# A change to a kernel

A Trainium2 kernel in raw Bass. Each change is traced through the code before it is run; then its result is given, and at the end why.

## The inputs

From the reference program:

~~~python
kernel_name = 'mk_sandwich_d1_jaxref_r4_6f48b5'
~~~

The reference program's inputs, by name, type and shape:

~~~text
L0_attn_x: float32 [4, 1024, 256]
L0_attn_w1: float32 [256, 256]
L0_attn_w2: float32 [256, 256]
L0_attn_w3: float32 [256, 256]
L0_attn_conv_w: float32 [256, 1, 3]
L0_attn_conv_b: float32 [256]
L0_attn_A_w: float32 [512, 256]
L0_attn_A_b: float32 [512]
L0_attn_B_w: float32 [512, 256]
L0_attn_B_b: float32 [512]
L0_attn_C_w: float32 [256, 512]
L0_attn_C_b: float32 [256]
L0_attn_D_w: float32 [256, 256]
L0_attn_D_b: float32 [256]
L0_attn_dl_w: float32 [512, 256]
L0_attn_dl_b: float32 [512]
L0_ffn_ln_gamma: float32 [256]
L0_ffn_ln_beta: float32 [256]
L0_ffn_router_w: float32 [256, 8]
L0_ffn_gate_up_w: float32 [8, 256, 2048]
L0_ffn_down_w: float32 [8, 1024, 256]
L0_ffn_shared_gate_up_w: float32 [256, 512]
L0_ffn_shared_down_w: float32 [256, 256]
~~~

## The kernel

This version passes the check below. Parts that the changes do not touch are left out, as marked.

~~~python
import concourse.bass as bass
from concourse import mybir
from contextlib import ExitStack
F32 = mybir.dt.float32
F32R = mybir.dt.float32r
I32 = mybir.dt.int32
ALU = mybir.AluOpType
ACT = mybir.ActivationFunctionType
AX = mybir.AxisListType
P = 128
B, L, D, H = 4, 1024, 256, 512
E, F, FS, K = 8, 1024, 256, 2
T = B * L
DC, HC, FC, SC = D // P, H // P, F // P, FS // P
HALF = 512
HT = HALF // P
LT = L // P
TT = T // P
# ... lines 19 to 23 left out
DD_AT = C_AT + HC * D
W_COLS = DD_AT + DC * D
W1_AT, W2_AT, W3_AT = 0, DC * D, 2 * DC * D
RT_AT = 3 * DC * D
F_COLS = RT_AT + DC * E
SGU_AT, SDN_AT = 0, DC * 2 * FS
S_COLS = SDN_AT + SC * D
V_CW, V_CB = 0, 3 * DC
V_AB = V_CB + DC
V_BB, V_DLB = V_AB + HC, V_AB + 2 * HC
V_CDB = V_DLB + HC
V_G, V_BE = V_CDB + 2 * DC, V_CDB + 3 * DC
V_COLS = V_BE + DC
G = 256
GT = G // P
NG = (T * K + E * (G - 1)) // G
CW = 4 * P + D
MAXG = T // G + 1
CAP = T + G
WB = E * FC // B
def split_weights(nc, weights, full, consts, w_hi, w_lo, w_full, vec, ident, zeros, ones, neg_half, neg_one, eps, tables):
    with ExitStack() as ctx:
        raw = ctx.enter_context(nc.sbuf_tensor("raw_w", [P, W_COLS], F32))
        loaded = [ctx.enter_context(nc.semaphore(f"prep_loaded{i}")) for i in range(len(weights))]
        vec_loaded = ctx.enter_context(nc.semaphore("vec_loaded"))
        full_loaded = ctx.enter_context(nc.semaphore("full_loaded"))
# ... lines 50 to 70 left out
        def _(act):
            for n, (r, hi, lo, at, src, chunks) in enumerate(parts):
                cols = chunks * src.shape[1]
                act.wait_ge(loaded[n], 16)
                nc.scalar.activation(hi[:, at:at + cols], r[:, at:at + cols], ACT.Copy).then_inc(hi_ready, 1)
# ... lines 76 to 89 left out
        def _(pool):
            nc.gpsimd.memset(ident[:, :], 0.0).then_inc(made, 1)
            pool.wait_ge(made, 1)
            nc.gpsimd.affine_select(out=ident[:, :], in_=ident[:, :], compare_op=ALU.not_equal, fill=1.0,
# ... lines 94 to 102 left out
def mixer(nc, x, w_e, w_s, xs_dram, x1_dram, n_dram, pick, val, slot_f, fill, w_hi, w_lo, w_full, vec, ident, zeros, ones, neg_half, neg_one, eps):
    with ExitStack() as ctx:
        def sb(name, shape, dt=F32):
            return ctx.enter_context(nc.sbuf_tensor(name, shape, dt))
        def sem(name):
            return ctx.enter_context(nc.semaphore(name))
        x_in = sb("x_in", [P, LT, D])
# ... lines 110 to 120 left out
        h_hi = [sb(f"h_hi{i}", [P, HC, HALF], F32R) for i in range(2)]
        h_lo = [sb(f"h_lo{i}", [P, HC, HALF], F32R) for i in range(2)]
        s = sb("s", [P, DC, HALF])
# ... lines 124 to 130 stand in the diff
        ve = sb("ve", [P, LT])
        rs = sb("rs", [P, LT])
        nm = sb("nm", [P, LT])
# ... lines 134 to 142 left out
        nm4 = sb("nm4", [P, HT])
# ... lines 144 to 150 left out
        run_sum = sb("run_sum", [P, E, HT])
        count = sb("count", [P, E])
        offset = sb("offset", [P, E])
        before = sb("before", [P, P])
        slot_half = sb("slot_half", [P, HT, K])
        slot_now = sb("slot_now", [P, HT, K], I32)
        e_raw = sb("e_raw", [P, 2, CW])
        e_high = sb("e_high", [P, 2, CW])
        banks = [ctx.enter_context(nc.psum_tensor(f"bank{i}", [P, HALF], F32)) for i in range(8)]
        x_loaded = sem("x_loaded")
        xr_loaded = sem("xr_loaded")
        x1_stored, n_stored, scattered = sem("x1_stored"), sem("n_stored"), sem("scattered")
        stats_seen, sp_seen = sem("stats_seen"), sem("sp_seen")
        a_order, d_order, start_made = sem("a_order"), sem("d_order"), sem("start_made")
        pool_a, pool_d = sem("pool_a"), sem("pool_d")
        mv_ready, rs_ready, xn_ready = sem("mv_ready"), sem("rs_ready"), sem("xn_ready")
        t1_done, xt_ready = sem("t1_done"), sem("xt_ready")
# ... lines 168 to 177 left out
        mv2_ready, rs2_ready, yn_ready = sem("mv2_ready"), sem("rs2_ready"), sem("yn_ready")
        x1_ready, mv3_ready, rs4_ready, n2_ready = sem("x1_ready"), sem("mv3_ready"), sem("rs4_ready"), sem("n2_ready")
        t2_done, xnt_ready, logits_done = sem("t2_done"), sem("xnt_ready"), sem("logits_done")
        shifted, probs_exp, counted = sem("shifted"), sem("probs_exp"), sem("counted")
        counts_done, route_steps, slots_ready = sem("counts_done"), sem("route_steps"), sem("slots_ready")
        e_raw_loaded = [sem(f"e_raw_loaded{i}") for i in range(2)]
        e_stored = [sem(f"e_split_stored{i}") for i in range(2)]
        e_hi_made, e_lo_made = sem("e_hi_made"), sem("e_lo_made")
        pool_seen, before_set, before_made = sem("pool_seen"), sem("before_set"), sem("before_made")
        block = ctx.enter_context(nc.Block())
        y_n = g[:, :, :].rearrange("p c l -> p (c l)").rearrange("p (t d) -> p t d", d=D)
        LINKS = 20 + 2 * K
# ... lines 190 to 192 left out
        counts = banks[5][:, HT * E:(HT + 2) * E]
        ORDER = {
            "tensor":
                "a2 d0.4' d1.11'' d1.0' d1.1' d1.2' d0.7' a3 d0.8' d0.9' d1.4' dl0 dl1 d0.11' dl2 dl3 "
                "b0 b1 dl4 b2 dl5 d1.7' b3 dl6 b4 d1.8' d0.0 b5 d0.1 dl7 b6 d0.2 b7 d1.9'",
            "scalar":
                "a1 abar7' w13' hi6' w14' hi7' d1.10'' w15' a2 d0.6' w0 d1.1' d0.16' w1 a3 d1.2' d0.7' w2 a4 d0.8' w3 "
                "a5 w4 d0.10' w5 exp0 ln0 exp1 ln1 d1.6' w6 exp2 exp3 w7 abar0 ln2 abar1 w8 d1.16' hi0 ln3 exp4 abar2 w9 "
                "hi1 abar3 ln4 exp5 hi2 w10 d1.7' exp6 hi3 ln5 ln6 w11 abar4 abar5 d1.8' w12 d0.1 exp7 hi4 abar6 hi5 "
                "ln7 d0.2",
            "vector":
                "a0 w12' cap7' scan6' da7' w13' d0.3' scan7' w14' d1.10'' d1.11'' w15' d0.5' d1.12'' d0.6' w0 w1 d1.3' "
# ... lines 205 to 212 stand in the diff
            for word in ORDER[name].split():
                stage = word.rstrip("'")
# ... lines 215 to 232 left out
            with eng.Fori(lags, B) as b:
                turn(b, 0, lags)
            for b in range(B, B + lags):
                turn(b, b - B + 1, lags)
# ... lines 237 to 239 left out
        def _(sp):
            def load_x(b):
                sp.dma_start(x_in[:, :, :], x[b, :, :].rearrange("(t p) d -> p t d", p=P)).then_inc(x_loaded, 16)
            def passed(semaphore, value):
                sp.wait_ge(semaphore, value)
                sp.sem_inc(sp_seen, 1)
            def rows_of(half):
                return slice(half * HALF, (half + 1) * HALF)
            def load_xr(b, half):
                k = b * 2 + half
                passed(x1_stored, k * 16 + 16)
                passed(n2_ready, k + 1)
                sp.dma_start(xr[:, :, :], x[b, rows_of(half), :].rearrange("(t p) d -> p t d", p=P)).then_inc(xr_loaded, 16)
            def store_x1(b, half):
                passed(x1_ready, b * 2 + half + 1)
# ... lines 255 to 261 stand in the diff
                sp.wait_ge(e_lo_made, b * WB + n + 1)
                to = w_s[b * 2 + n // FC, n % FC, :, :]
                sp.dma_start(to[:, 0:CW], e_high[:, n % 2, :]).then_inc(e_stored[n % 2], 16)
                sp.dma_start(to[:, CW:2 * CW], e_raw[:, n % 2, :]).then_inc(e_stored[n % 2], 16)
                if isinstance(b, int) and b * WB + n == B * WB - 1:
                    return
                if not (isinstance(b, int) and b * WB + n == 0):
                    sp.wait_ge(e_stored[(n + 1) % 2], b * (WB // 2 * 32) + (n + 1) // 2 * 32)
                load_raw(b + (n + 1) // WB, (n + 1) % WB)
            load_x(0)
            load_raw(0, 0)
            for n in range(6):
                next_chunk(0, n)
            passed(t1_done, 4)
            load_x(1)
            for n in range(6, 12):
                next_chunk(0, n)
# ... lines 279 to 297 left out
            with sp.Fori(1, B - 1) as b:
                batch_dmas(b, False)
            batch_dmas(B - 1, True)
            load_xr(B - 1, 0)
            for n in range(12, 16):
                next_chunk(B - 1, n)
            store_x1(B - 1, 0)
            store_n(B - 1, 0)
            load_xr(B - 1, 1)
            store_x1(B - 1, 1)
            store_n(B - 1, 1)
            sp.wait_ge(x1_stored, 16 + 32 * B)
            sp.wait_ge(n_stored, 16 + 32 * B)
            for i in range(2):
                sp.wait_ge(e_stored[i], 32 * B * WB // 2)
        @block.tensor
        def _(pe):
            def product(out, hi, lo, x_hi, x_lo, first, last):
                nc.tensor.matmul(out, hi, x_hi, start=first, stop=False)
                nc.tensor.matmul(out, hi, x_lo, start=False, stop=False)
                return nc.tensor.matmul(out, lo, x_hi, start=False, stop=last)
            def full(out, w, x, first, last):
                return nc.tensor.matmul(out, w, x, start=first, stop=last)
            def a_stage(b, a):
                if a == 2:
                    pe.wait_ge(xn_ready, b + 1)
                    pe.wait_ge(bx_ready, b * NU + 2)
                    for n in range(4):
                        half, c = n // 2, n % 2
                        for t in range(HT):
                            i = nc.tensor.transpose(banks[n][:, t * P:(t + 1) * P],
                                                    x_in[:, half * HT + t, c * P:(c + 1) * P], ident[:, :])
                        i.then_inc(t1_done, 1)
                if a == 3:
                    for n in range(4):
# ... lines 333 to 335 left out
                        for c in range(DC):
                            i = full(banks[n][:, :], W(w_full, W1_AT, c, D, o * P), xt[:, c, cols], c == 0, c == DC - 1)
                        i.then_inc(u_done, 1)
            def dl_a(b, n):
# ... lines 340 to 344 left out
                for at, bank, done, free in ((DL_AT, n % 2, dl_done, delta_ready), (A_AT, 2 + n % 2, a_done, da_ready)):
                    pe.wait_ge(free, b * NU + n + 1)
                    for c in range(DC):
                        i = product(banks[bank][:, :], W(w_hi, at, c, H, j * P), W(w_lo, at, c, H, j * P),
                                    xs_hi[:, c, cols], xs_lo[:, c, cols], c == 0, c == DC - 1)
                    i.then_inc(done, 1)
            def b_unit(b, n):
# ... lines 352 to 354 left out
                for c in range(DC):
                    i = product(banks[4][:, :], W(w_hi, B_AT, c, H, j * P), W(w_lo, B_AT, c, H, j * P),
# ... lines 357 to 363 left out
            def d_stage(k, half, d):
                if d in (0, 1):
# ... lines 366 to 369 left out
                    out = banks[6 + o][:, :]
                    for c in range(DC):
                        product(out, W(w_hi, DD_AT, c, D, o * P), W(w_lo, DD_AT, c, D, o * P),
# ... lines 373 to 375 left out
                    for c in range(HC):
                        i = product(out, W(w_hi, C_AT, c, D, o * P), W(w_lo, C_AT, c, D, o * P),
                                    h_hi[half][:, c, :], h_lo[half][:, c, :], False, c == HC - 1)
                    i.then_inc(s_done, 1)
                if d == 2:
                    pe.wait_ge(s_ready, 2 * k + 2)
                    for o in range(DC):
                        for c in range(DC):
                            i = full(banks[6 + o][:, :], W(w_full, W2_AT, c, D, o * P), s[:, c, :], c == 0, c == DC - 1)
                        i.then_inc(g_done, 1)
                if d == 4:
                    pe.wait_ge(z_ready, k + 1)
                    for t in range(HT):
                        at = (t % 2) * D
                        out = banks[6 + t // 2][:, at:at + D]
                        toks = slice(t * P, (t + 1) * P)
                        for c in range(DC):
                            full(out, g[:, c, toks], W(w_full, W3_AT, c, D, 0, D), c == 0, False)
                        for c in range(DC):
                            part = banks[6 + t // 2][:, at + c * P:at + (c + 1) * P]
                            i = full(part, s[:, c, toks], ident[:, :], False, c == DC - 1)
                        i.then_inc(w3_done, 1)
                if d in (7, 8):
                    c = d - 7
                    if c == 0:
                        pe.wait_ge(n2_ready, k + 2)
                        pe.wait_ge(slots_ready, k + 1)
# ... lines 403 to 409 stand in the diff
                    for t in range(HT):
                        toks = slice(t * P, (t + 1) * P)
                        for c in range(DC):
                            i = full(banks[5][:, t * E:(t + 1) * E], xnt[:, c, toks], W(w_full, RT_AT, c, E, 0, E),
                                     c == 0, c == DC - 1)
                    i.then_inc(logits_done, 1)
                if d == 11:
                    pe.wait_ge(counted, k + 1)
                    if isinstance(k, int) and k == 0:
# ... lines 419 to 423 left out
        def _(act):
# ... lines 425 to 429 left out
            def a_stage(b, a):
                if a == 1:
                    act.wait_ge(rs_ready, b + 1)
                    for t in range(LT):
                        i = nc.scalar.activation(x_in[:, t, :], x_in[:, t, :], ACT.Identity, bias=nm[:, t:t + 1],
                                                 scale=rs[:, t:t + 1])
                    i.then_inc(xn_ready, 1)
                if a == 2:
                    if not (isinstance(b, int) and b == 0):
                        act.wait_ge(xs_lo_ready, b)
                    for n in range(4):
                        half, c = n // 2, n % 2
                        act.wait_ge(t1_done, b * 4 + n + 1)
                        nc.scalar.activation(xt[:, c, half * HALF:(half + 1) * HALF], banks[n][:, :],
                                             ACT.Copy).then_inc(xt_ready, 1)
                if a == 3:
                    act.wait_ge(cv_ready, b * 2 + 2)
                    for n in range(4):
                        half, o = n // 2, n % 2
                        act.wait_ge(u_done, b * 4 + n + 1)
                        nc.scalar.activation(u[:, o, 1 + half * HALF:1 + (half + 1) * HALF],
                                             banks[n][:, :], ACT.Copy).then_inc(u_copied, 1)
                if a == 4:
                    for o in range(DC):
                        act.wait_ge(u_copied, b * 4 + 3 + o)
                        nc.scalar.activation(cv[:, o, :], u[:, o, 1:L + 1], ACT.Identity,
                                             bias=vec[:, V_CB + o:V_CB + o + 1],
                                             scale=vec[:, V_CW + 3 * o + 1:V_CW + 3 * o + 2]).then_inc(cv0_ready, 1)
                if a == 5:
# ... lines 459 to 462 left out
                    for o in range(DC):
                        act.wait_ge(silu_ready, b * 2 + o + 1)
                        nc.scalar.activation(xs_hi[:, o, :], cv[:, o, :], ACT.Copy).then_inc(xs_hi_ready, 1)
            def c_stage(b, kind, n):
                if kind != "hi":
                    take_table("exp_ln")
                if kind == "exp":
# ... lines 470 to 472 left out
                    nc.scalar.activation(delta[:, n % 2, :], banks[n % 2][:, :], ACT.Exp,
                                         bias=vec[:, V_DLB + j:V_DLB + j + 1]).then_inc(exp_ready, 1)
                if kind == "ln":
                    act.wait_ge(capped, b * NU + n + 1)
                    nc.scalar.activation(delta[:, n % 2, :], delta[:, n % 2, :], ACT.Ln, bias=1.0).then_inc(ln_ready, 1)
# ... lines 478 to 481 left out
                if kind == "hi":
                    half, j = UNITS[n]
                    act.wait_ge(h_ready, b * NU + n + 1)
                    nc.scalar.activation(h_hi[half][:, j, :], h[:, n % 2, :], ACT.Copy).then_inc(h_hi_ready, 1)
            def d_stage(k, half, d):
                if d == 1:
                    act.wait_ge(w3_done, k * 4 + 4)
                    for o in range(DC):
                        act.wait_ge(s_done, 2 * k + o + 3)
                        bank = banks[6 + o]
                        nc.scalar.activation(s[:, o, :], bank[:, :], ACT.Identity, bias=cdb[:, o:o + 1]).then_inc(s_ready, 1)
                if d == 2:
                    take_table("silu")
                    if not (isinstance(k, int) and k == 0):
                        act.wait_ge(x1_ready, k)
                    for o in range(DC):
                        act.wait_ge(g_done, 2 * k + o + 1)
                        nc.scalar.activation(g[:, o, :], banks[6 + o][:, :], ACT.Silu).then_inc(g_ready, 1)
                if d == 6:
                    act.wait_ge(rs2_ready, k + 1)
                    for t in range(HT):
                        i = nc.scalar.activation(y_n[:, t, :], banks[6 + t // 2][:, (t % 2) * D:(t % 2 + 1) * D],
                                                 ACT.Identity, bias=nm2[:, t:t + 1], scale=rs2[:, t:t + 1])
# ... lines 505 to 515 stand in the diff
                    c = d - 7
                    act.wait_ge(t2_done, 2 * k + c + 1)
                    nc.scalar.activation(xnt[:, c, :], banks[5][:, :], ACT.Identity,
                                         bias=vec[:, V_BE + c:V_BE + c + 1],
                                         scale=vec[:, V_G + c:V_G + c + 1]).then_inc(xnt_ready, 1)
                if d == 10:
                    take_table("exp_ln")
                    act.wait_ge(shifted, k + 1)
                    nc.scalar.activation(prob[:, :, :], prob[:, :, :], ACT.Exp).then_inc(probs_exp, 1)
            def w_stage(b, n):
                act.wait_ge(e_raw_loaded[n % 2], b * (WB // 2 * 16) + n // 2 * 16 + 16)
                nc.scalar.activation(e_high[:, n % 2, :].bitcast(F32R), e_raw[:, n % 2, :], ACT.Copy).then_inc(e_hi_made, 1)
            run(act, "scalar", a_stage, c_stage, d_stage, w_stage)
        @block.vector
        def _(dve):
            def moments(source, stats, out, n, order, count, ready):
                for t in range(n):
                    i = nc.vector.bn_stats(stats[:, t, :], source(t))
                i.then_inc(order, 1)
                dve.wait_ge(order, count)
                dve.sem_inc(stats_seen, 1)
# ... lines 537 to 556 left out
            def c_stage(b, kind, n):
# ... lines 558 to 561 left out
                if kind == "da":
                    dve.wait_ge(ln_ready, b * NU + n + 1)
                    nc.vector.scalar_tensor_tensor(out=delta[:, n % 2, :], in0=banks[n % 2][:, :],
# ... lines 565 to 568 left out
                    nc.vector.scalar_tensor_tensor(out=decay[:, n % 2, :], in0=banks[2 + n % 2][:, :],
                                                   scalar=vec[:, V_AB + j:V_AB + j + 1], in1=delta[:, n % 2, :],
                                                   op0=ALU.add, op1=ALU.mult).then_inc(da_ready, 1)
                if kind == "scan":
# ... lines 573 to 582 left out
                    nc.vector.scalar_tensor_tensor(out=bx[:, :], in0=banks[4][:, :],
# ... lines 584 to 589 left out
            def d_stage(k, half, d):
# ... lines 591 to 593 left out
                out = lambda t: banks[6 + t // 2][:, (t % 2) * D:(t % 2 + 1) * D]
# ... lines 595 to 597 left out
                if d == 6:
                    dve.wait_ge(yn_ready, k + 2)
                    dve.wait_ge(xr_loaded, k * 16 + 16)
                    nc.vector.tensor_tensor(xr[:, :, :], xr[:, :, :], y_n[:, :, :], ALU.add).then_inc(x1_ready, 1)
                    dve.wait_ge(x1_ready, k + 1)
                    moments(lambda t: xr[:, t, :], st2[:, HT:, :], mv2[:, HT:, :], HT, d_order, k * 2 + 2, mv3_ready)
                tiles = bass.ds(k * HT, HT)
# ... lines 605 to 609 left out
                if d == 10:
                    l = banks[5][:, 0:HT * E].rearrange("p (t e) -> p t e", e=E)
# ... lines 612 to 614 left out
                if d == 11:
# ... lines 616 to 619 left out
                    for m in range(K):
# ... lines 621 to 635 left out
                if d == 12:
# ... lines 637 to 641 left out
                    link(nc.vector.tensor_tensor(run_sum[:, :, :], run_sum[:, :, :],
                                                 offset[:, :].unsqueeze(2).to_broadcast([P, E, HT]), ALU.add), 19)
                    for m in range(K):
                        link(nc.vector.tensor_tensor(score[:, :, :], pick[m][:, tiles, :],
                                                     run_sum[:, :, :].rearrange("p e t -> p t e"), ALU.mult), 20 + 2 * m)
                        link(nc.vector.tensor_reduce(slot_half[:, :, m:m + 1], score[:, :, :], AX.X, ALU.add), 21 + 2 * m)
                    nc.vector.tensor_copy(slot_now[:, :, :], slot_half[:, :, :]).then_inc(slots_ready, 1)
                    nc.vector.tensor_copy(slot_f[:, tiles, :], slot_half[:, :, :])
            for pad in (0, L + 1):
                nc.vector.memset(u[:, :, pad:pad + 1], 0.0)
            nc.vector.tensor_tensor(cdb[:, :], vec[:, V_CDB:V_CDB + DC], vec[:, V_CDB + DC:V_CDB + 2 * DC],
                                    ALU.add).then_inc(start_made, 1)
# ... lines 654 to 658 left out
            dve.sem_inc(slots_ready, 1)
            dve.sem_inc(yn_ready, 1)
            dve.sem_inc(route_steps, 1)
            dve.sem_inc(delta_ready, 2)
            dve.sem_inc(da_ready, 2)
            dve.sem_inc(bx_ready, 2)
            dve.sem_inc(cv_ready, 2)
            dve.sem_inc(n2_ready, 1)
            def w_stage(b, n):
                dve.wait_ge(e_hi_made, b * WB + n + 1)
                nc.vector.tensor_tensor(e_raw[:, n % 2, :], e_raw[:, n % 2, :], e_high[:, n % 2, :],
                                        ALU.subtract).then_inc(e_lo_made, 1)
            run(dve, "vector", a_stage, c_stage, d_stage, w_stage)
        @block.gpsimd
        def _(pool):
            def chain(order, first, steps):
# ... lines 675 to 700 left out
            def d_stage(k, half, d):
# ... lines 702 to 707 left out
                if d == 6:
                    var = mv2[:, HT:2 * HT, 1]
                    pool.wait_ge(mv3_ready, k + 1)
                    chain(pool_d, k * 11 + 3, [(ve3[:, :], var, eps[:, 0:HT], ALU.add),
# ... lines 712 to 717 left out
                                              (nm4[:, :], mv2[:, HT:2 * HT, 0], rs4[:, :], ALU.mult),
                                              (nm4[:, :], nm4[:, :], neg_one[:, 0:HT], ALU.mult)]).then_inc(rs4_ready, 1)
                if d >= 12:
                    t = d - 12
                    if t == 0:
                        pool.wait_ge(slots_ready, k + 2)
                        pool.sem_inc(pool_seen, 1)
# ... lines 725 to 731 stand in the diff
                                    base=0, pattern=[[1, P]], channel_multiplier=-1).then_inc(before_made, 1)
            pool.sem_inc(h_lo_ready, 2)
            pool.sem_inc(s_done, 2)
            pool.sem_inc(w3_done, 4)
            pool.sem_inc(x1_stored, 16)
            pool.sem_inc(n_stored, 16)
            run(pool, "gpsimd", a_stage, c_stage, d_stage)
            pool.wait_ge(scattered, 2 * B * 16 * HT * K)
TC = 4
NC = TT // TC
def token_rows(dram):
    return dram.rearrange("b l d -> (b l) d").rearrange("(c t p) d -> c p t d", t=TC, p=P)
def plan(nc, shared, s_hi, s_lo, xs_dram, pick, val, slot_f, fill, slot, weight, group_expert, group_change, group_row, zeros, tables):
    with ExitStack() as ctx:
        def sb(name, shape, dt=F32):
            return ctx.enter_context(nc.sbuf_tensor(name, shape, dt))
        def sem(name):
            return ctx.enter_context(nc.semaphore(name))
        raw_s = sb("raw_s", [P, S_COLS])
        start_row, limits, group_no, number = tables
        end_row = sb("end_row", [P, E], I32)
# ... lines 753 to 771 left out
        def _(sp):
# ... lines 773 to 776 left out
            for e in range(E):
                row = sp.value_load(end_row[0:1, e:e + 1], min_val=e * CAP, max_val=e * CAP + T)
                sp.dma_start(xs_dram[bass.ds(row, G), :].rearrange("(p m) d -> p (m d)", p=P),
                             zeros[:, 0:GT * D]).then_inc(ends_cleared, 16)
            sp.wait_ge(ends_cleared, 16 * E)
        @block.scalar
        def _(act):
            for n, (at, src, chunks) in enumerate(shared):
                cols = slice(at, at + chunks * src.shape[1])
                act.wait_ge(loaded[n], 16)
                nc.scalar.activation(s_hi[:, cols], raw_s[:, cols], ACT.Copy).then_inc(s_hi_ready, 1)
# ... lines 788 to 794 left out
        def _(dve):
# ... lines 796 to 826 left out
            for k in range(K):
# ... lines 828 to 831 left out
            nc.vector.tensor_copy(slot[:, :, :], slot_f[:, :, :])
            link(nc.vector.tensor_tensor(total[:, :], val[0][:, :], val[1][:, :], ALU.add))
            link(nc.vector.reciprocal(total[:, :], total[:, :]))
            for k in range(K):
                nc.vector.tensor_tensor(weight[:, :, k], val[k][:, :], total[:, :], ALU.mult)
def experts(nc, w_s, xs_dram, y_dram, group_expert, group_change, group_row, vec, ident):
    with ExitStack() as ctx:
        def sb(name, shape, dt=F32):
            return ctx.enter_context(nc.sbuf_tensor(name, shape, dt))
        def sem(name):
            return ctx.enter_context(nc.semaphore(name))
        LAG = 3
        w = sb("w_ring", [P, FC, 2 * CW], F32R)
        e_hi, e_lo = w[:, :, 0:CW], w[:, :, CW:2 * CW]
        rows = sb("x_rows", [P, 2, GT, D])
# ... lines 847 to 852 left out
        y = sb("y", [P, 2, GT, D])
# ... lines 854 to 857 left out
        loaded = [sem(f"chunk_loaded{f}") for f in range(FC)]
# ... lines 859 to 872 left out
        def _(sp):
            def load_rows(g, par):
                row = sp.value_load(group_row[0:1, bass.ds(g, 1)], min_val=0, max_val=E * CAP - G)
                sp.dma_start(rows[:, par, :, :], xs_dram[bass.ds(row, G), :].rearrange("(t p) d -> p t d", p=P)
                             ).then_inc(rows_loaded[par], 16)
            def load_chunk(g, f, e, new):
                sp.wait_ge(down_done, g * FC + f + 1)
# ... lines 880 to 884 left out
            def turn(g, par):
                e = sp.value_load(group_expert[0:1, bass.ds(g, 1)], min_val=0, max_val=E - 1)
                new = sp.value_load(group_change[0:1, bass.ds(g, 1)], min_val=0, max_val=1)
                for f in range(FC):
                    load_chunk(g, f, e, new)
                    if f == 1:
                        if not (isinstance(g, int) and g == 0):
                            sp.wait_ge(x_turned, g * DC + DC)
                        load_rows(g + 1, 1 - par)
                        if not (isinstance(g, int) and g < 2):
# ... lines 895 to 907 left out
        def _(pe):
            def turn_rows(g, par, c):
                if c == 0:
                    pe.wait_ge(rows_loaded[par], (g_half(g, par)) * 16 + 16)
                pe.wait_ge(x_f_ready, g * DC + c + 1)
                for t in range(GT):
                    i = nc.tensor.transpose(x_ps[:, t * P:(t + 1) * P], rows[:, par, t, c * P:(c + 1) * P], ident[:, :])
                i.then_inc(x_turned, 1)
            def gate_up(g, par, f):
# ... lines 917 to 919 left out
                pe.wait_ge(h_ready, g * FC + f + 1)
# ... lines 921 to 928 left out
            def down(g, par, f):
                pe.wait_ge(h_lo_ready, g * FC + f + 1)
                if f == 0:
                    pe.wait_ge(y_ready, g + 1)
                for t in range(GT):
                    toks = slice(t * P, (t + 1) * P)
                    out = down_ps[par][t][:, 0:D]
                    nc.tensor.matmul(out, hg_hi[:, f % 4, toks], e_hi[:, f, 4 * P:CW], start=f == 0, stop=False)
                    nc.tensor.matmul(out, hg_hi[:, f % 4, toks], e_lo[:, f, 4 * P:CW], start=False, stop=False)
                    i = nc.tensor.matmul(out, hg_lo[:, f % 4, toks], e_hi[:, f, 4 * P:CW], start=False, stop=f == FC - 1)
                i.then_inc(down_done, 1)
            def turn(g, par):
                for f in range(FC):
# ... lines 942 to 944 left out
                    elif not (isinstance(g, int) and g == 0):
                        down(g - 1, 1 - par, FC + f - LAG)
# ... lines 947 to 951 left out
            for f in range(FC - LAG, FC):
                down(NG - 1, (NG - 1) % 2, f)
        @block.scalar
        def _(act):
            def rows_hi(g, par, c):
                act.wait_ge(x_turned, g * DC + c + 1)
                nc.scalar.activation(xg_hi[:, par, c, :], x_ps[:, 0:G], ACT.Identity,
                                     bias=vec[:, V_BE + c:V_BE + c + 1],
                                     scale=vec[:, V_G + c:V_G + c + 1]).then_inc(x_hi_ready, 1)
                nc.scalar.activation(xg_f[:, c, :], x_ps[:, 0:G], ACT.Identity,
                                     bias=vec[:, V_BE + c:V_BE + c + 1],
                                     scale=vec[:, V_G + c:V_G + c + 1]).then_inc(x_f_ready, 1)
            def h_high(g, f):
                act.wait_ge(h_ready, g * FC + f + 1 + 2)
                nc.scalar.activation(hg_hi[:, f % 4, :], gate[:, f % 4, :], ACT.Copy).then_inc(h_hi_ready, 1)
            def turn(g, par):
                for f in range(FC):
                    if f >= 1:
                        h_high(g, f - 1)
                    elif not (isinstance(g, int) and g == 0):
                        h_high(g - 1, FC - 1)
                    act.wait_ge(clipped, g * FC + f + 1)
# ... lines 974 to 976 left out
            act.sem_inc(down_done, FC)
# ... lines 978 to 980 left out
            h_high(NG - 1, FC - 1)
        @block.vector
        def _(dve):
# ... lines 984 to 987 left out
            def copy_y(g, par):
                dve.wait_ge(down_done, (g + 1) * FC + FC)
                dve.wait_ge(y_stored[par], (g_half(g, par)) * 16 + 16)
                for t in range(GT):
                    i = nc.vector.tensor_copy(y[:, par, t, :], down_ps[par][t][:, 0:D])
                i.then_inc(y_ready, 1)
            def h_low(g, f):
                dve.wait_ge(h_hi_ready, g * FC + f + 1)
                nc.vector.tensor_tensor(hg_lo[:, f % 4, :], gate[:, f % 4, :], hg_hi[:, f % 4, :],
                                        ALU.subtract).then_inc(h_lo_ready, 1)
            def turn(g, par):
                for f in range(FC):
                    dve.wait_ge(gu_done, g * FC + f + 1)
# ... lines 1001 to 1004 left out
                    elif not (isinstance(g, int) and g == 0):
                        h_low(g - 1, FC - 1)
                    dve.wait_ge(silu_ready, g * FC + f + 1)
                    nc.vector.tensor_tensor(gate[:, f % 4, :], gu_ps[f % 2][:, G:2 * G], gate[:, f % 4, :],
                                            ALU.mult).then_inc(h_ready, 1)
                    if f == LAG and not (isinstance(g, int) and g == 0):
# ... lines 1011 to 1013 left out
            dve.sem_inc(x_f_ready, 1)
            dve.sem_inc(h_ready, 2)
            dve.sem_inc(y_ready, 2)
            for par in range(2):
                dve.sem_inc(y_stored[par], 16)
# ... lines 1019 to 1021 left out
            h_low(NG - 1, FC - 1)
            copy_y(NG - 1, 0)
def g_half(g, par):
    if isinstance(g, int):
        return g // 2
    return (g - par) // 2
def combine(nc, y_dram, n_dram, x1_dram, out, slot, weight, s_hi, s_lo, vec, ident, neg_half, eps):
    with ExitStack() as ctx:
        def sb(name, shape, dt=F32):
            return ctx.enter_context(nc.sbuf_tensor(name, shape, dt))
        def sem(name):
            return ctx.enter_context(nc.semaphore(name))
        x1 = sb("c_x1", [P, 2, TC, D])
        n_rows = sb("c_n", [P, 2, TC, D])
        ye = sb("c_ye", [P, 2, TC, K, D])
        acc = sb("c_acc", [P, 2, TC, D])
# ... lines 1038 to 1071 left out
        def _(sp):
            def load_n(c, par):
                sp.dma_start(n_rows[:, par, :, :], token_rows(n_dram)[c, :, :, :]).then_inc(n_loaded[par], 16)
# ... lines 1075 to 1085 left out
            def x1_next(c, par):
                sp.wait_ge(stored[par], g_half(c, par) * 16 + 16)
# ... lines 1088 to 1104 left out
        def _(pool):
# ... lines 1106 to 1112 left out
            for c in range(NC):
                if c >= 2:
                    pool.wait_ge(mixed, c - 1)
                for t in range(TC):
                    for k in range(K):
                        nc.gpsimd.indirect_dma_start(
                            out=ye[:, c % 2, t, k, :], out_offset=None, in_=y_dram,
                            in_offset=bass.IndirectOffsetOnAxis(ap=slot[:, c * TC + t, k:k + 1], axis=0)
# ... lines 1121 to 1125 left out
        def _(pe):
            def turned(c, par):
                pe.wait_ge(n_loaded[par], g_half(c, par) * 16 + 16)
                pe.wait_ge(nt_hi_ready, c * DC + DC)
                pe.wait_ge(nt_f_ready, c * DC + DC)
                for f in range(DC):
                    for t in range(TC):
                        i = nc.tensor.transpose(nt_ps[f][:, t * P:(t + 1) * P], n_rows[:, par, t, f * P:(f + 1) * P],
                                                ident[:, :])
# ... lines 1135 to 1146 left out
            def down(c):
                pe.wait_ge(mixed_one, c + 1)
                pe.wait_ge(hid_lo_ready, c + 1)
                for t in range(TC):
                    toks = slice(t * P, (t + 1) * P)
                    out_ps = down_ps[t // 2][:, (t % 2) * D:(t % 2 + 1) * D]
                    for f in range(SC):
                        cols = slice(SDN_AT + f * D, SDN_AT + (f + 1) * D)
# ... lines 1155 to 1170 left out
        def _(act):
            def turned(c):
                for f in range(DC):
# ... lines 1174 to 1177 left out
                    nc.scalar.activation(nt_hi[:, f, :], nt_ps[f][:, :], ACT.Identity, bias=b, scale=g).then_inc(nt_hi_ready, 1)
                    nc.scalar.activation(nt_f[:, f, :], nt_ps[f][:, :], ACT.Identity, bias=b, scale=g).then_inc(nt_f_ready, 1)
# ... lines 1180 to 1183 left out
            def hidden_high(c):
                act.wait_ge(down_done, c + 1)
                act.wait_ge(hid_ready, c * SC + SC + SC)
                nc.scalar.activation(hid_hi[:, :, :], gate[:, :, :], ACT.Copy).then_inc(hid_hi_ready, 1)
# ... lines 1188 to 1194 left out
            act.sem_inc(nt_hi_ready, DC)
            act.sem_inc(nt_f_ready, DC)
# ... lines 1197 to 1202 left out
        def _(dve):
# ... lines 1204 to 1206 left out
            def clip(c, f):
                dve.wait_ge(gate_done, c * SC + f + 1)
                if f == 0 and not (isinstance(c, int) and c == 0):
# ... lines 1210 to 1218 left out
            def mix(c, par, m):
                if m == 0:
                    dve.wait_ge(out_ready, c + 1)
                    dve.wait_ge(down_done, c + 2)
                    dve.wait_ge(gathered[par], g_half(c, par) * 16 * TC * K + 16 * TC * K)
                for t in range(TC):
                    before = down_ps[t // 2][:, (t % 2) * D:(t % 2 + 1) * D] if m == 0 else acc[:, par, t, :]
                    j = nc.vector.scalar_tensor_tensor(out=acc[:, par, t, :], in0=ye[:, par, t, m, :],
                                                       scalar=weight[:, bass.ds(c * TC + t, 1), m:m + 1].rearrange("p t k -> p (t k)"),
                                                       in1=before, op0=ALU.mult, op1=ALU.add)
                j.then_inc(mixed_one if m == 0 else mixed, 1)
            def stats(c, par):
# ... lines 1231 to 1235 left out
                dve.sem_inc(seen, 1)
# ... lines 1237 to 1245 left out
            def finish(c, par):
                dve.wait_ge(normed, c + 1)
                dve.wait_ge(x1_loaded[par], g_half(c, par) * 16 + 16)
# ... lines 1249 to 1268 left out
            dve.sem_inc(mixed_one, 1)
            dve.sem_inc(out_ready, 2)
            dve.sem_inc(hid_ready, SC)
            dve.sem_inc(up_done, SC)
            dve.sem_inc(down_done, 1)
# ... lines 1274 to 1283 left out
def program(nc, d, out):
    scratch = lambda name, shape: nc.dram_tensor(name, shape, F32, kind="Internal").ap()
    x1_dram = scratch("x1_scratch", (B, L, D))
    n_dram = scratch("n_scratch", (B, L, D))
    xs_dram = scratch("xs_scratch", (E * CAP, D))
    y_dram = scratch("y_scratch", (NG * G, D))
    w_s = scratch("w_split", (E, FC, P, 2 * CW))
    with ExitStack() as ctx:
        def sb(name, shape, dt=F32):
            return ctx.enter_context(nc.sbuf_tensor(name, shape, dt))
        vec = sb("vec", [P, V_COLS])
        slot = sb("slot", [P, TT, K], I32)
# ... lines 1296 to 1304 left out
        ident = sb("ident", [P, P])
# ... lines 1306 to 1345 left out
~~~

## The check

Each version is built for the chip and then run in the instruction-level simulator with its race detector on. The run must end, and the outputs must be finite and agree with the reference within bounds. A version can fail by a data race, a semaphore race, a deadlock, NaN or inf, wrong values, a read of memory that it has not written, or a refusal by the build. The simulator fills memory that was never written with NaN and refuses most reads of bytes that still belong to an earlier tile.

## Change 1, to the kernel above

~~~diff
--- before.py
+++ after.py
@@ -124,7 +124,7 @@
         g = sb("g", [P, DC, HALF])
         xr = sb("xr", [P, HT, D])
         xnt = sb("xnt", [P, DC, HALF])
-        n2 = sb("n2", [P, HT, D])
+        n2 = sb("n2", [P, 2, HT, D])
         cdb = sb("cdb", [P, DC])
         st = sb("st", [P, LT, 6])
         mv = sb("mv", [P, LT, 2])
@@ -205,8 +205,8 @@
                 "w2 a4 w3 d0.10' w4 a6 d0.11' w5 cap0 d1.5' da0 cap1 w6 d0.12' da1 cap2 w7 d1.6' cap3 scan0 w8 da2 scan1 "
                 "cap4 da3 w9 scan2 da4 w10 scan3 cap5 cap6 w11 da5 scan4 da6 scan5",
             "gpsimd":
-                "a0 lo5' lo6' lo7' d0.5' d1.12'' d1.13'' d1.14'' d1.15'' d0.6' d1.5' d0.12' d0.13' d0.14' "
-                "d0.15' d1.6' lo0 lo1 lo2 lo3 lo4",
+                "a0 lo5' lo6' lo7' d0.5' d0.6' d1.12'' d1.13'' d1.14'' d1.15'' d1.5' d1.6' d0.12' lo0 d0.13' lo1 "
+                "d0.14' lo2 d0.15' lo3 lo4",
         }
         def run(eng, name, a_stage, c_stage, d_stage, w_stage=None):
             order = []
@@ -255,7 +255,7 @@
                 sp.dma_start(x1_dram[b, rows_of(half), :].rearrange("(t p) d -> p t d", p=P), xr[:, :, :]).then_inc(x1_stored, 16)
             def store_n(b, half):
                 passed(n2_ready, b * 2 + half + 2)
-                sp.dma_start(n_dram[b, rows_of(half), :].rearrange("(t p) d -> p t d", p=P), n2[:, :, :]).then_inc(n_stored, 16)
+                sp.dma_start(n_dram[b, rows_of(half), :].rearrange("(t p) d -> p t d", p=P), n2[:, half, :, :]).then_inc(n_stored, 16)
             def load_raw(b, n):
                 sp.dma_start(e_raw[:, n % 2, :], w_e[b * 2 + n // FC, n % FC, :, :]).then_inc(e_raw_loaded[n % 2], 16)
             def next_chunk(b, n):
@@ -403,7 +403,7 @@
                     else:
                         pe.wait_ge(xnt_ready, 2 * k + 1)
                     for t in range(HT):
-                        i = nc.tensor.transpose(banks[5][:, t * P:(t + 1) * P], n2[:, t, c * P:(c + 1) * P], ident[:, :])
+                        i = nc.tensor.transpose(banks[5][:, t * P:(t + 1) * P], n2[:, half, t, c * P:(c + 1) * P], ident[:, :])
                     i.then_inc(t2_done, 1)
                 if d == 9:
                     pe.wait_ge(xnt_ready, 2 * k + 2)
@@ -505,11 +505,11 @@
                     i.then_inc(yn_ready, 1)
                 if d == 16:
                     act.wait_ge(rs4_ready, k + 1)
-                    act.wait_ge(n_stored, k * 16 + 16)
-                    if not (isinstance(k, int) and k == 0):
-                        act.wait_ge(scattered, k * 16 * HT * K)
+                    if not (isinstance(k, int) and k < 2):
+                        act.wait_ge(n_stored, k * 16)
+                        act.wait_ge(scattered, k * 16 * HT * K - 16 * HT * K)
                     for t in range(HT):
-                        i = nc.scalar.activation(n2[:, t, :], xr[:, t, :], ACT.Identity, bias=nm4[:, t:t + 1],
+                        i = nc.scalar.activation(n2[:, half, t, :], xr[:, t, :], ACT.Identity, bias=nm4[:, t:t + 1],
                                                  scale=rs4[:, t:t + 1])
                     i.then_inc(n2_ready, 1)
                 if d in (7, 8):
@@ -725,7 +725,7 @@
                     for m in range(K):
                         nc.gpsimd.indirect_dma_start(
                             out=xs_dram, out_offset=bass.IndirectOffsetOnAxis(ap=slot_now[:, t, m:m + 1], axis=0),
-                            in_=n2[:, t, :], in_offset=None).then_inc(scattered, 16)
+                            in_=n2[:, half, t, :], in_offset=None).then_inc(scattered, 16)
             nc.gpsimd.memset(before[:, :], 1.0).then_inc(before_set, 1)
             pool.wait_ge(before_set, 1)
             nc.gpsimd.affine_select(out=before[:, :], in_=before[:, :], compare_op=ALU.is_gt, fill=0.0,
~~~

### Trace

1. The hunks in order.
 - `n2` goes from `[P, HT, D]` to `[P, 2, HT, D]`, 4096 to 8192 bytes per partition.
 - The gpsimd order moves `d0.6'` ahead of `d1.12''`..`d1.15''`, moves `d1.6'` ahead of `d0.12'`, and interleaves lo0..lo2 with the d0 scatters.
 - `store_n` reads `n2[:, half]` (n_stored).
 - PE d7/d8 transposes read `n2[:, half, t, ...]` into bank 5.
 - Scalar d16 writes `n2[:, half]`. Its waits on n_stored and scattered each drop by one half and are skipped for k < 2.
 - The scatter reads `n2[:, half, t, :]`, with offsets still from the single `slot_now` (scattered).

2. Shapes. `n2[:, half, t, :]` is [P, 256], as before, and `n2[:, half, :, :]` is [P, 4, 256], matching the DRAM view. With k = 2b + half, k's parity is half, so writer, store, transpose and scatter name the same slot. Growth is 4 KiB; the full SBUF total cannot be formed from the printed lines.

3. Does the new pool order hang? Pool `d1.6'` waits `mv3_ready >= k + 1`, from vector `d1.6'`. The vector list has `d0.12' da1 cap2 w7 d1.6'`. Vector `d0.12'` needs routing of half 0, fed by PE `d0.11'`, not by that half's pool scatters. Pool `d0.6'` now precedes `d1.12''`; its input comes from vector `d0.6'`, with no visible need for the k-1 scatters. Pool lo0 needs scalar hi0, which follows scalar `d1.16'`. For odd k, `d1.16'` wants scatters through k-2, which are `d1.12''`..`d1.15''`, earlier in the pool list. For even k, `d0.16'` wants scatters through k-2, issued last turn. No cycle appears in the printed lines.

4. Values of the n_stored wait. Pool seeds `pool.sem_inc(n_stored, 16)`. Store j then brings the in-order total to 16 + 16(j+1).
 - At k = 2 the wait is `n_stored >= 32`, intended to mean store 0 has finished reading slot 0.
 - At k = 3 it is 48, stores 0 and 1.
 - At k = 7 it is 112, stores 0..5.
 The arithmetic is right if stores complete in order.

5. Can another store supply those 16? `store_n` waits only through `passed(n2_ready, b * 2 + half + 2)`. n2_ready is seeded with 1, so store 1 goes out once n2_ready is 3, after activation k = 1. In the old code activation 1 had waited `n_stored >= 32`, meaning store 0 complete, before raising n2_ready. So at most one store was in flight at that wait. In the new code k = 1 takes neither wait.

6. Does the SP queue order the two completions? The Trainium skill's DMA page says completion is not FIFO per issuing engine, and that two DMAs in flight sharing a semaphore let a wait pass from a mixture of their increments; each in-flight slot wants its own semaphore. Nothing printed between the stores waits on n_stored: `load_xr` waits x1_stored and n2_ready, and `store_x1` waits x1_ready. The only other visible n_stored wait on SP is the final `16 + 32 * B`. Lines 279 to 297 are left out, but `batch_dmas` is built of these same helpers in the printed tail, where `store_n(B - 1, 0)` and `store_n(B - 1, 1)` have only an xr load and an x1 store between them.

7. The same question for scattered. One half issues HT*K = 8 indirect DMAs, 128 in all. At k = 2 the new wait is `2*128 - 128 = 128`, intended as all 8 of k = 0. At k = 3 it is 256. Scatters of k = 1 are pool `d1.12''`..`d1.15''` in turn 2. Their gate is `slots_ready >= k + 2`, not scattered. Pool's `d0.6'`, which raises rs4_ready for k = 2, now precedes them, so Scalar's wait for 128 can be pending while both k = 0's tail and k = 1's DMAs run. Different increments can make up 128. The old wait at k demanded `k * 128`, every scatter issued up to then, a total that only one set could reach. Elsewhere the kernel splits such pairs, for example `e_stored[n % 2]` and `rows_loaded[par]`; here neither semaphore is split.

8. `slot_now` stays single. Vector d12 writes it by `tensor_copy(slot_now[:, :, :], ...)`, and scatter k-1 reads it as offsets. Formerly the scalar wait for all scatters preceded n2, logits and hence d12 of k. Now n2 at k only waits through k-2, and pool `d0.6'` precedes the k-1 scatters. For k = 2, vector `d0.12'` may write while k = 1's scatters are unissued. The signal `pool.sem_inc(pool_seen, 1)` fires before the DMAs, so it would not cover them. Lines 637 to 641 are left out and could hold a direct wait; no printed line orders this pair. It is a possible data race beside the semaphore one.

9. Are rs4 and nm4 safe with pool `d1.6'` earlier? Its mv3_ready follows vector `d1.6'`, which waits `yn_ready >= k + 2` from scalar `d1.6'`. That sits after `d0.16'` in the scalar order, and the engine queue is strict FIFO. The chain closes before pool rewrites nm4.

10. The transposes' slot reuse: activation k = 2 overwrites slot 0, read by transposes k = 0. Bank 5 use at k = 1 waits `slots_ready >= k + 1`, i.e. routing of k = 0, and scalar's own `t2_done` wait in d7/d8 of k = 0 comes earlier on the same engine. That closes.

11. Weighing. The shapes and the stage order hold. The reduced `scattered` wait is a partial count on a semaphore with two generations of DMAs in flight, first met at k = 2 and independent of hidden Vector lines. The slot_now conflict could be reported as a data race instead, but it rests partly on left-out waits. The forecast is that the check stops on a semaphore race over `scattered`, with a data race as the runner-up.

Verdict before the run: it fails with a semaphore race (chance of passing: 8 in 100).

### Result

The version failed with a data race.

~~~text
RaceCondition: Single-core race (core 0)
WRITE(slot_now) without proper synchronization with prior op READ(slot_now) that updates scattered to 16, but this WRITE only waited on scattered >= 0.
Prior Instruction I-4253 :  PL DMACopy out=[dt.float32@xs_scratch_set:[[256, 34816], [1, 256]]] in=[dt.float32@n2_set:[[2048, 128], [1, 256]], dt.int32@slot_now_set:[[8, 128], [1, 1]], R[Pool_last_index_4251]] queue=qPoolDynamic mode=Copy oob_is_err=True cce_op=AluOpType.bypass single_packet=False ant_dge_precooked=False  update:S[scattered]+=16
Current Instruction I-3482 : DVE TensorCopy wait:S[route_steps]>=R[DVE_tmp_3479] out=[dt.int32@slot_now_set:[[8, 128], [1, 8]]] in=[dt.float32@slot_half_set:[[8, 128], [1, 8]]]  update:S[slots_ready]++1
~~~

## Trying a fix

Step 8: the WRITE is Vector's `slot_now` copy for k = 1, knowing `scattered >= 0`; the READ is k = 0's first scatter, raising it to 16. The shortened wait dropped the order. Each half gets its own `slot_now`; step 7 calls for `scattered` split likewise, and `n_stored` is split with it.

~~~diff
--- before.py
+++ after.py
@@ -154,5 +154,5 @@
         before = sb("before", [P, P])
         slot_half = sb("slot_half", [P, HT, K])
-        slot_now = sb("slot_now", [P, HT, K], I32)
+        slot_now = sb("slot_now", [P, 2, HT, K], I32)
         e_raw = sb("e_raw", [P, 2, CW])
         e_high = sb("e_high", [P, 2, CW])
@@ -160,5 +160,7 @@
         x_loaded = sem("x_loaded")
         xr_loaded = sem("xr_loaded")
-        x1_stored, n_stored, scattered = sem("x1_stored"), sem("n_stored"), sem("scattered")
+        x1_stored = sem("x1_stored")
+        n_stored = [sem(f"n_stored{i}") for i in range(2)]
+        scattered = [sem(f"scattered{i}") for i in range(2)]
         stats_seen, sp_seen = sem("stats_seen"), sem("sp_seen")
         a_order, d_order, start_made = sem("a_order"), sem("d_order"), sem("start_made")
@@ -256,5 +258,5 @@
             def store_n(b, half):
                 passed(n2_ready, b * 2 + half + 2)
-                sp.dma_start(n_dram[b, rows_of(half), :].rearrange("(t p) d -> p t d", p=P), n2[:, half, :, :]).then_inc(n_stored, 16)
+                sp.dma_start(n_dram[b, rows_of(half), :].rearrange("(t p) d -> p t d", p=P), n2[:, half, :, :]).then_inc(n_stored[half], 16)
             def load_raw(b, n):
                 sp.dma_start(e_raw[:, n % 2, :], w_e[b * 2 + n // FC, n % FC, :, :]).then_inc(e_raw_loaded[n % 2], 16)
@@ -308,6 +310,6 @@
             store_n(B - 1, 1)
             sp.wait_ge(x1_stored, 16 + 32 * B)
-            sp.wait_ge(n_stored, 16 + 32 * B)
             for i in range(2):
+                sp.wait_ge(n_stored[i], 16 * B)
                 sp.wait_ge(e_stored[i], 32 * B * WB // 2)
         @block.tensor
@@ -507,6 +509,6 @@
                     act.wait_ge(rs4_ready, k + 1)
                     if not (isinstance(k, int) and k < 2):
-                        act.wait_ge(n_stored, k * 16)
-                        act.wait_ge(scattered, k * 16 * HT * K - 16 * HT * K)
+                        act.wait_ge(n_stored[half], (k - half) * 8)
+                        act.wait_ge(scattered[half], (k - half) * 8 * HT * K)
                     for t in range(HT):
                         i = nc.scalar.activation(n2[:, half, t, :], xr[:, t, :], ACT.Identity, bias=nm4[:, t:t + 1],
@@ -646,5 +648,5 @@
                                                      run_sum[:, :, :].rearrange("p e t -> p t e"), ALU.mult), 20 + 2 * m)
                         link(nc.vector.tensor_reduce(slot_half[:, :, m:m + 1], score[:, :, :], AX.X, ALU.add), 21 + 2 * m)
-                    nc.vector.tensor_copy(slot_now[:, :, :], slot_half[:, :, :]).then_inc(slots_ready, 1)
+                    nc.vector.tensor_copy(slot_now[:, half, :, :], slot_half[:, :, :]).then_inc(slots_ready, 1)
                     nc.vector.tensor_copy(slot_f[:, tiles, :], slot_half[:, :, :])
             for pad in (0, L + 1):
@@ -725,6 +727,6 @@
                     for m in range(K):
                         nc.gpsimd.indirect_dma_start(
-                            out=xs_dram, out_offset=bass.IndirectOffsetOnAxis(ap=slot_now[:, t, m:m + 1], axis=0),
-                            in_=n2[:, half, t, :], in_offset=None).then_inc(scattered, 16)
+                            out=xs_dram, out_offset=bass.IndirectOffsetOnAxis(ap=slot_now[:, half, t, m:m + 1], axis=0),
+                            in_=n2[:, half, t, :], in_offset=None).then_inc(scattered[half], 16)
             nc.gpsimd.memset(before[:, :], 1.0).then_inc(before_set, 1)
             pool.wait_ge(before_set, 1)
@@ -735,7 +737,7 @@
             pool.sem_inc(w3_done, 4)
             pool.sem_inc(x1_stored, 16)
-            pool.sem_inc(n_stored, 16)
             run(pool, "gpsimd", a_stage, c_stage, d_stage)
-            pool.wait_ge(scattered, 2 * B * 16 * HT * K)
+            for i in range(2):
+                pool.wait_ge(scattered[i], B * 16 * HT * K)
 TC = 4
 NC = TT // TC
~~~

At k = 2 and 3 Scalar waits for 16 and 128 on that half's semaphores, exactly store and scatters k - 2; later increments follow the wait. The `slot_now` write of k follows through n2, transposes and logits. The cost is 32 bytes per partition and two semaphores. Remaining risks are a left-out use of the changed names, and a second fault such as scatters of neighbouring halves now overlapping in `xs_dram`. A pass is likely. Chance of passing: 77 in 100.

The patched version passed the check.

The pass confirms that a `slot_now` per half, with `n_stored` and `scattered` split by half, satisfies the check; the patched version was not run on a chip. It cures the fault and keeps the doubled `n2`, the shorter waits and the new gpsimd order. The run does not show that the split semaphores were needed, since they were not tested apart from the `slot_now` hunk. The seed on `n_stored` went with the split.

## Why change 1 failed

The deciding rule comes from the message: an engine's write must be ordered after a prior DMA's read of the same bytes, here through a wait on `scattered`. The Trainium skill's architecture overview says engines are independent and unsynchronised access to the same memory is a real hazard. Before the change, Scalar's d16 at k = 1 waited for all 128 of k = 0, and `n2_ready`, the transposes and the logits carried that to Vector's d12. On a chip, offsets overwritten early could send rows to wrong slots (not run).

The trace in hindsight. Step 11 ranked wrongly. It put the semaphore race first and made `slot_now` the runner-up because it "rests partly on left-out waits". Step 8 had found the buffer and the mechanism, but tested k = 2 against the scatters of k = 1.

The printed condition `if not (isinstance(k, int) and k < 2)` lets k = 1 take neither the `n_stored` wait nor the `scattered` wait. The write of k = 1 can therefore meet the scatters of k = 0, one half before the waits at k = 2 on which steps 5 to 7 rest. Asking which other buffers the old `scattered` wait guarded, and when each is first rewritten, would have given this order.

The mixed count of step 7 is a second suspicion that no run reported. The Trainium skill's DMA page supports the concern: two DMAs in flight on one semaphore can fill each other's count. The patched version does not have it, since it splits `n_stored` and `scattered` by half, but no run kept the shared semaphores with the doubled `slot_now`.

To carry over. When a buffer is doubled and its reuse wait is relaxed by one generation, list every other buffer that the old wait also protected, including DMA offset tables, and test the first iteration that rewrites each of them under the skipped or weaker wait.
